# Tile-major token order for the routing tables, masked queries and combine one-hots of an attention plus MoE kernel

A Trainium2 kernel in raw Bass, reviewed for correctness before it was run.

## The reference

~~~python
import numpy as np
import jax
import jax.numpy as jnp
def _softmax(x, axis=-1):
    return jax.nn.softmax(x, axis=axis)
def _gelu(x):
    return jax.nn.gelu(x, approximate=True)
def _silu(x):
    return jax.nn.silu(x)
def _sigmoid(x):
    return jax.nn.sigmoid(x)
def _layernorm(x, axis=-1, eps=1e-05):
    m = jnp.mean(x, axis=axis, keepdims=True)
    v = jnp.var(x, axis=axis, keepdims=True)
    return (x - m) / jnp.sqrt(v + eps)
def _scatter_add(tgt, idx, src, axis=0):
    return tgt.at[idx].add(src)
def _segment_sum(src, seg, n):
    return jax.ops.segment_sum(src, seg, n)
kernel_name = 'mk_prb_d1_jaxref_r4_da2450'
def setup_inputs(seed: int=0):
    np.random.seed(seed)
    _w = jnp.asarray
    def _L0_attn_setup():
        import jax, jax.numpy as jnp
        import numpy as np
        EMBED_DIM = 256
        NUM_HEADS = 16
        HEAD_DIM = EMBED_DIM // NUM_HEADS
        def _sinusoid_pos_emb(seq_len, dim):
            pos = jnp.arange(seq_len, dtype=jnp.float32)
            idx = jnp.arange(dim // 2, dtype=jnp.float32)
            inv_freq = 1.0 / 10000.0 ** (2.0 * idx / dim)
            ang = pos[:, None] * inv_freq[None, :]
            return jnp.concatenate([jnp.sin(ang), jnp.cos(ang)], axis=-1)
        def _relative_shift(x):
            b, h, s, _ = x.shape
            x = jnp.pad(x, ((0, 0), (0, 0), (0, 0), (1, 0)))
            x = x.reshape(b, h, s + 1, s)
            return x[:, :, 1:, :].reshape(b, h, s, s)
        key = jax.random.key(seed)
        ks = jax.random.split(key, 12)
        D = EMBED_DIM
        sc = 1.0 / np.sqrt(D)
        inp = {'x': jax.random.normal(ks[0], (2, 512, D), dtype=jnp.float32)}
        for i, name in enumerate(['Wq', 'Wk', 'Wv', 'Wp', 'Wo']):
            inp[name] = jax.random.normal(ks[1 + i], (D, D), dtype=jnp.float32) * sc
            inp['b' + name[1].lower()] = jnp.zeros((D,), dtype=jnp.float32)
        inp['u'] = jax.random.normal(ks[6], (1, NUM_HEADS, 1, HEAD_DIM), dtype=jnp.float32) * 0.05
        inp['v'] = jax.random.normal(ks[7], (1, NUM_HEADS, 1, HEAD_DIM), dtype=jnp.float32) * 0.05
        return inp
    _L0_attn_in = _L0_attn_setup()
    def _L0_ffn_setup():
        import jax, jax.numpy as jnp
        import numpy as np
        N, T, D = (4, 1024, 256)
        NUM_EXPERTS = 8
        EXPERT_CAP = 2.0
        MLP_RATIO = 4
        HIDDEN = MLP_RATIO * D
        key = jax.random.key(seed)
        k1, k2, k3, k4 = jax.random.split(key, 4)
        x = jax.random.normal(k1, (N, T, D), dtype=jnp.float32)
        gate_w = jax.random.truncated_normal(k2, -2.0, 2.0, (D, NUM_EXPERTS), dtype=jnp.float32) * 0.02
        w1 = jax.random.normal(k3, (NUM_EXPERTS, D, HIDDEN), dtype=jnp.float32) * 0.02
        w2 = jax.random.normal(k4, (NUM_EXPERTS, HIDDEN, D), dtype=jnp.float32) * 0.02
        return {'x': x, 'gate_w': gate_w, 'w1': w1, 'w2': w2}
    _L0_ffn_in = _L0_ffn_setup()
    _d = {'L0_attn_x': _L0_attn_in['x'], 'L0_attn_Wq': _L0_attn_in['Wq'], 'L0_attn_bq': _L0_attn_in['bq'], 'L0_attn_Wk': _L0_attn_in['Wk'], 'L0_attn_bk': _L0_attn_in['bk'], 'L0_attn_Wv': _L0_attn_in['Wv'], 'L0_attn_bv': _L0_attn_in['bv'], 'L0_attn_Wp': _L0_attn_in['Wp'], 'L0_attn_bp': _L0_attn_in['bp'], 'L0_attn_Wo': _L0_attn_in['Wo'], 'L0_attn_bo': _L0_attn_in['bo'], 'L0_attn_u': _L0_attn_in['u'], 'L0_attn_v': _L0_attn_in['v'], 'L0_ffn_gate_w': _L0_ffn_in['gate_w'], 'L0_ffn_w1': _L0_ffn_in['w1'], 'L0_ffn_w2': _L0_ffn_in['w2']}
    _x0 = _d['L0_attn_x']
    _d['L0_attn_x'] = jax.random.normal(jax.random.fold_in(jax.random.key(seed), 1), (32, 512, 256), dtype=_x0.dtype)
    del _x0
    return _d
def reference(L0_attn_x, L0_attn_Wq, L0_attn_bq, L0_attn_Wk, L0_attn_bk, L0_attn_Wv, L0_attn_bv, L0_attn_Wp, L0_attn_bp, L0_attn_Wo, L0_attn_bo, L0_attn_u, L0_attn_v, L0_ffn_gate_w, L0_ffn_w1, L0_ffn_w2):
    def _L0_attn_ref(x, Wq, bq, Wk, bk, Wv, bv, Wp, bp, Wo, bo, u, v):
        import jax, jax.numpy as jnp
        import numpy as np
        EMBED_DIM = 256
        NUM_HEADS = 16
        HEAD_DIM = EMBED_DIM // NUM_HEADS
        def _sinusoid_pos_emb(seq_len, dim):
            pos = jnp.arange(seq_len, dtype=jnp.float32)
            idx = jnp.arange(dim // 2, dtype=jnp.float32)
            inv_freq = 1.0 / 10000.0 ** (2.0 * idx / dim)
            ang = pos[:, None] * inv_freq[None, :]
            return jnp.concatenate([jnp.sin(ang), jnp.cos(ang)], axis=-1)
        def _relative_shift(x):
            b, h, s, _ = x.shape
            x = jnp.pad(x, ((0, 0), (0, 0), (0, 0), (1, 0)))
            x = x.reshape(b, h, s + 1, s)
            return x[:, :, 1:, :].reshape(b, h, s, s)
        B, S, D = x.shape
        H, P = (NUM_HEADS, HEAD_DIM)
        def heads(t):
            return t.reshape(B, S, H, P).transpose(0, 2, 1, 3)
        q = heads(x @ Wq + bq)
        k = heads(x @ Wk + bk)
        val = heads(x @ Wv + bv)
        pos = _sinusoid_pos_emb(S, D) @ Wp + bp
        pos = pos.reshape(S, H, P).transpose(1, 0, 2)
        content_score = jnp.einsum('bhsp,bhtp->bhst', q + u, k)
        pos_score = jnp.einsum('bhsp,htp->bhst', q + v, pos)
        pos_score = _relative_shift(pos_score)
        score = (content_score + pos_score) / jnp.sqrt(jnp.float32(P))
        weights = jax.nn.softmax(score, axis=-1)
        out = jnp.einsum('bhst,bhtp->bhsp', weights, val)
        out = out.transpose(0, 2, 1, 3).reshape(B, S, D)
        return out @ Wo + bo
    def _L0_ffn_ref(x, gate_w, w1, w2):
        import jax, jax.numpy as jnp
        import numpy as np
        N, T, D = (4, 1024, 256)
        NUM_EXPERTS = 8
        EXPERT_CAP = 2.0
        MLP_RATIO = 4
        HIDDEN = MLP_RATIO * D
        x = x.astype(jnp.float32)
        n, t, d = x.shape
        k = int(EXPERT_CAP * t / NUM_EXPERTS)
        scores = jnp.einsum('ntd,de->nte', x, gate_w)
        probs = jax.nn.softmax(scores, axis=-1)
        probs = jnp.transpose(probs, (0, 2, 1))
        g, m = jax.lax.top_k(probs, k)
        xin = jax.vmap(lambda xb, mb: xb[mb])(x, m)
        h = jax.nn.gelu(jnp.einsum('nekd,edf->nekf', xin, w1))
        h = jnp.einsum('nekf,efd->nekd', h, w2)
        weighted = g[..., None] * h
        flat_idx = (m + jnp.arange(n, dtype=m.dtype)[:, None, None] * t).reshape(-1)
        out = jnp.zeros((n * t, d), dtype=jnp.float32).at[flat_idx].add(weighted.reshape(-1, d))
        out = out.reshape(n, t, d)
        return out.astype(jnp.bfloat16)
    x = L0_attn_x
    xn = _layernorm(x, axis=-1)
    x = x + _L0_attn_ref(xn, L0_attn_Wq, L0_attn_bq, L0_attn_Wk, L0_attn_bk, L0_attn_Wv, L0_attn_bv, L0_attn_Wp, L0_attn_bp, L0_attn_Wo, L0_attn_bo, L0_attn_u, L0_attn_v) + _L0_ffn_ref(xn, L0_ffn_gate_w, L0_ffn_w1, L0_ffn_w2)
    return x
_drawn_inputs = setup_inputs
def setup_inputs(seed=0):
    import zlib
    import numpy as np
    out = dict(_drawn_inputs(seed))
    spreads = {'L0_attn_bq': (0.0, 0.747),
     'L0_attn_bk': (0.0, 0.8),
     'L0_attn_bv': (0.0, 0.1),
     'L0_attn_bp': (0.0, 0.8),
     'L0_attn_bo': (0.0, 0.1)}
    factors = {'L0_attn_u': 8.0, 'L0_attn_v': 8.0}
    for name, (base, spread) in spreads.items():
        noise = np.random.default_rng([zlib.crc32(name.encode()), seed]).standard_normal(out[name].shape)
        drawn = base * np.exp(spread * noise) if base else spread * noise
        out[name] = jnp.asarray(drawn.astype(out[name].dtype))
    for name, factor in factors.items():
        out[name] = (out[name] * factor).astype(out[name].dtype)
    return out
~~~

## The kernel before

This version passed the check below.

Parts that the change does not touch are left out, as marked.

~~~python
from contextlib import ExitStack
import numpy as np
import concourse.bass as bass
from concourse import mybir
ALU = mybir.AluOpType
ACT = mybir.ActivationFunctionType
F32 = mybir.dt.float32
F32R = mybir.dt.float32r
BF16 = mybir.dt.bfloat16
AX_X = mybir.AxisListType.X
P = 128
D = 256
DC = D // P
B = 32
S = 512
TT = S // P
H = 16
HD = D // H
NQ = 4
QH = H // NQ
PH = 2
NP = H // PH
PR = PH * HD
COPIES = P // PR
NE = 8
F = 1024
FC = F // P
CAP = 2 * S // NE
HALF = B // 2
GB = 4
NG = B // GB
EPS = 1e-5
NEG = -3.0e38
SPLITS = ((0, 0), (0, 1), (1, 0))
# ... lines 35 to 51 left out
class Memory:
    def __init__(self, nc, ctx, phase):
        self.nc, self.ctx, self.phase = nc, ctx, phase
    def sb(self, name, shape, dt=F32):
        return self.ctx.enter_context(self.nc.sbuf_tensor(f"{self.phase}_{name}", shape, dt))
    def ps(self, name, shape):
        return self.ctx.enter_context(self.nc.psum_tensor(f"{self.phase}_{name}", shape, F32))
    def sem(self, name):
        return self.ctx.enter_context(self.nc.semaphore(f"{self.phase}_{name}"))
def shape_constants():
# ... lines 62 to 67 left out
    slots = np.tile(np.arange(CAP, dtype=np.float32), (P, 1))
# ... lines 69 to 75 left out
def norm_phase(nc, x, gate_w, ident_d, xn_d, xt_d, gate):
    with ExitStack() as ctx:
# ... lines 78 to 105 left out
        with nc.Block() as block:
            @block.sync
            def _(sp):
                sp.dma_start(ident[:, :], ident_d).then_inc(const_in, 16)
                sp.dma_start(gw[:, :, :], gate_w.rearrange("(c p) e -> p c e", p=P)).then_inc(const_in, 16)
                def body(i):
                    for s in range(2):
                        b = i * 2 + s
                        wait_alone(sp, normed, b + 1)
                        sp.dma_start(xn_d[bass.ds(b, 1)].rearrange("o p t d -> p (o t) d"), xn[:, s]).then_inc(stored[s], 16)
                        wait_alone(sp, low, b + 1)
                        sp.dma_start(xt_d[bass.ds(b, 1)].rearrange("o p k c t -> p (o k) c t"), xts[:, s].bitcast(F32)).then_inc(stored[s], 16)
                first_apart(sp, B // 2, body)
                for s in range(2):
                    sp.wait_ge(stored[s], 32 * (B // 2))
            @block.gpsimd
            def _(pool):
# ... lines 123 to 129 left out
            def _(dve):
# ... lines 131 to 138 left out
                def body(i):
                    for s in range(2):
# ... lines 141 to 151 left out
                        dve.wait_ge(recip, b + 1)
                        wait(dve, stored[s], i * 32)
                        wait(dve, turned, b - 1)
                        for t in range(TT):
# ... lines 156 to 161 left out
            def _(act):
                act.wait_ge(split, 1)
                def keep_scores(b, s):
                    act.wait_ge(scored, b + 1)
                    act.activation(gate[:, bass.ds(b, 1)], gp[:, s:s + 1, 0:TT * NE].rearrange("p o (t e) -> p o t e", e=NE),
                                   ACT.Copy).then_inc(kept, 1)
                def body(i):
                    for s in range(2):
# ... lines 170 to 172 left out
                        act.wait_ge(turned, b + 1)
                        wait(act, stored[s], i * 32)
                        act.activation(xts[:, s, 0], tp[:, s], ACT.Copy).then_inc(high, 1)
                        if not (isinstance(i, int) and i == 0):
                            keep_scores(b - 2, s)
# ... lines 178 to 198 left out
                        for c in range(DC):
                            for t in range(TT):
                                ins = pe.transpose(tp[:, s, c, t * P:(t + 1) * P], xn[:, s, t, c * P:(c + 1) * P], ident[:, :])
                        ins.then_inc(turned, 1)
                        if not (isinstance(i, int) and b == 0):
                            scores(b - 1, 1 - s)
                first_apart(pe, B // 2, body)
                scores(B - 1, 1)
def route_phase(nc, ident_d, gate, slot_t, slot_d, prob_d):
    with ExitStack() as ctx:
        m = Memory(nc, ctx, "route")
        ident = m.sb("ident", [P, P])
        top = m.sb("top", [P, B * TT])
        den = m.sb("den", [P, B * TT])
        inv = m.sb("inv", [P, B * TT])
        probs = m.sb("probs", [P, B, TT, NE])
        by_tile = m.sb("by_tile", [P, TT, B, NE])
        rows = m.sb("rows", [P, 2, S])
        work = m.sb("work", [P, 2, S])
        best = m.sb("best", [P, 2, 8])
        mask = m.sb("mask", [P, 2, S])
        ones = m.sb("ones", [P, S])
        order = m.sb("order", [P, 2, S])
        slot = m.sb("slot", [P, 2, S])
        slot_b = m.sb("slot_b", [P, 2, S], BF16)
        tp = m.ps("tp", [P, 2, S])
        tb = m.ps("tb", [P, 2, S])
        const_in = m.sem("const_in")
        step = m.sem("step")
        exped = m.sem("exped")
        turned = m.sem("turned")
        row = m.sem("row")
        taken = [m.sem(f"taken{h}") for h in range(2)]
        slotted = m.sem("slotted")
        back = m.sem("back")
        stored = m.sem("stored")
        g3 = gate[:, :, :, :].rearrange("p b t e -> p (b t) e")
        p3 = probs[:, :, :, :].rearrange("p b t e -> p (b t) e")
        with nc.Block() as block:
            @block.sync
            def _(sp):
                sp.dma_start(ident[:, :], ident_d).then_inc(const_in, 16)
                wait_alone(sp, row, 2)
                sp.dma_start(prob_d.rearrange("(h r) t -> r h t", h=2), rows[:, :, :]).then_inc(stored, 16)
                wait_alone(sp, slotted, 2)
                sp.dma_start(slot_d.rearrange("(h r) t -> r h t", h=2), slot_b[:, :, :]).then_inc(stored, 16)
                wait_alone(sp, stored, 32)
            @block.vector
            def _(dve):
                dve.memset(ones[:, :], 1.0)
                dve.tensor_reduce(top[:, :], g3, AX_X, ALU.max).then_inc(step, 1)
                dve.wait_ge(step, 1)
                spread = top[:, :].unsqueeze(2).to_broadcast([P, B * TT, NE])
                dve.tensor_tensor(p3, g3, spread, ALU.subtract).then_inc(step, 1)
                dve.wait_ge(exped, 1)
                dve.tensor_reduce(den[:, :], p3, AX_X, ALU.add).then_inc(step, 1)
                dve.wait_ge(step, 3)
                dve.reciprocal(inv[:, :], den[:, :]).then_inc(step, 1)
                dve.wait_ge(step, 4)
                dve.tensor_tensor(by_tile[:, :, :, :].rearrange("p t b e -> p b t e"), probs[:, :, :, :],
                                  inv[:, :].rearrange("p (b t) -> p b t", t=TT).unsqueeze(3).to_broadcast([P, B, TT, NE]),
                                  ALU.mult).then_inc(step, 1)
                dve.wait_ge(turned, 1)
                for h in range(2):
                    dve.tensor_copy(rows[:, h], tp[:, h]).then_inc(row, 1)
                dve.wait_ge(row, 2)
                for k in range(CAP // 8):
                    for h in range(2):
                        src = rows if k == 0 else work
                        if k:
                            dve.wait_ge(taken[h], 2 * k)
                        dve.max(best[:, h], src[:, h]).then_inc(taken[h], 1)
                    for h in range(2):
                        src = rows if k == 0 else work
                        dve.wait_ge(taken[h], 2 * k + 1)
                        dve.match_replace(work[:, h], best[:, h], src[:, h], -1.0).then_inc(taken[h], 1)
                for h in range(2):
                    dve.wait_ge(taken[h], 2 * (CAP // 8))
                    dve.tensor_scalar(mask[:, h], work[:, h], 0.0, None, ALU.is_lt).then_inc(taken[h], 1)
                    dve.wait_ge(taken[h], 2 * (CAP // 8) + 1)
                    dve.tensor_tensor_scan(order[:, h], ones[:, :], mask[:, h], 0.0, ALU.mult, ALU.add).then_inc(taken[h], 1)
                    dve.wait_ge(taken[h], 2 * (CAP // 8) + 2)
                    dve.tensor_tensor(order[:, h], order[:, h], mask[:, h], ALU.mult).then_inc(taken[h], 1)
                    dve.wait_ge(taken[h], 2 * (CAP // 8) + 3)
                    dve.tensor_scalar(slot_b[:, h], order[:, h], -1.0, None, ALU.add)
                    dve.tensor_scalar(slot[:, h], order[:, h], -1.0, None, ALU.add).then_inc(slotted, 1)
                dve.wait_ge(back, 1)
                for h in range(2):
                    dve.tensor_copy(slot_t[:, h * HALF:(h + 1) * HALF].rearrange("p b t e -> p t b e"),
                                    tb[:, h].rearrange("p (t b e) -> p t b e", t=TT, e=NE))
            @block.scalar
            def _(act):
                act.wait_ge(step, 2)
                act.activation(p3, p3, ACT.Exp).then_inc(exped, 1)
            @block.tensor
            def _(pe):
                pe.wait_ge(const_in, 16)
                pe.wait_ge(step, 5)
                for h in range(2):
                    for t in range(TT):
                        ins = pe.transpose(tp[:, h, t * P:(t + 1) * P],
                                           by_tile[:, t, h * HALF:(h + 1) * HALF, :].rearrange("p b e -> p (b e)"), ident[:, :])
                ins.then_inc(turned, 1)
                pe.wait_ge(slotted, 2)
                for h in range(2):
                    for t in range(TT):
                        ins = pe.transpose(tb[:, h, t * P:(t + 1) * P], slot[:, h, t * P:(t + 1) * P], ident[:, :])
                ins.then_inc(back, 1)
def gather_phase(nc, slots_d, slot_t, xn_d, xin_d):
    with ExitStack() as ctx:
        m = Memory(nc, ctx, "gather")
        slots = m.sb("slots", [P, CAP])
        xn = m.sb("xn", [P, 2, TT, D])
# ... lines 312 to 329 left out
        with nc.Block() as block:
            @block.sync
            def _(sp):
                sp.dma_start(slots[:, :], slots_d).then_inc(const_in, 16)
                def body(i):
                    for s in range(2):
# ... lines 336 to 338 left out
                        for c in range(DC):
                            sp.dma_start(xin_d[:, bass.ds(b, 1), :, c].rearrange("e o p k -> p (o e) k"), out[:, s, c]).then_inc(stored[s], 16)
                first_apart(sp, B // 2, body)
                for s in range(2):
                    sp.wait_ge(stored[s], 32 * (B // 2))
            @block.gpsimd
            def _(pool):
# ... lines 346 to 352 left out
            def _(dve):
                dve.wait_ge(const_in, 16)
                def evacuate(b, s, turn):
                    wait(dve, stored[s], turn * 32)
                    for k in (0, 2):
                        dve.wait_ge(gathered, b * 4 + k + 1)
# ... lines 359 to 372 left out
            def _(act):
                def evacuate(b, s, turn):
                    wait(act, stored[s], turn * 32)
                    for k in (1, 3):
                        act.wait_ge(gathered, b * 4 + k + 1)
                        act.activation(out[:, s, k // 2, 4:8], gp[:, s, k].rearrange("p (e k) -> p e k", e=4),
                                       ACT.Copy).then_inc(out_b, 1)
                def body(i):
                    for s in range(2):
                        b = i * 2 + s
                        act.wait_ge(x_in[s], (i + 1) * 16)
                        wait(act, gathered, (b - 1) * 4)
                        act.activation(xs[:, s, 0], xn[:, s], ACT.Copy).then_inc(high, 1)
                        if not (isinstance(i, int) and b == 0):
                            evacuate(b - 1, 1 - s, i + s - 1)
# ... lines 388 to 407 left out
def attention_phase(nc, w, consts, xt_d, xs_d, att_d, sums_d):
    sin_d, ident_d, keep_d = consts
    LEAD = 5
    LAG = 2
    NX = 8
    NW = 2
    BH = 2 * H
    PAIRS = 2 * NP
    Q_AHEAD = 4
    K_AHEAD = 1
    ITERS = B // 2
    with ExitStack() as ctx:
        m = Memory(nc, ctx, "att")
        ident = m.sb("ident", [P, P])
        keep = m.sb("keep", [P, PH])
        bias_u = m.sb("bias_u", [P, NP])
        bias_v = m.sb("bias_v", [P, NP])
        bias_k = m.sb("bias_k", [P, NP])
        bias_p = m.sb("bias_p", [P, NP])
        raw = m.sb("raw", [P, 3, NP])
        bv = m.sb("bv", [P, D])
        wq = m.sb("wq", [P, 2, DC, NP, P], F32R)
        wk = m.sb("wk", [P, 2, DC, NP, P], F32R)
        wv = m.sb("wv", [P, 2, DC, D], F32R)
        pos = m.sb("pos", [P, NP, S], F32R)
        shifted = m.sb("shifted", [P, NX, TT, S])
        wst = shifted[:, 2].rearrange("p t s -> p (t s)").rearrange("p (k c n) -> p k c n", k=4, c=DC)
        wpd = shifted[:, 1].rearrange("p t s -> p (t s)").rearrange("p (c q n) -> p c q n", c=DC, q=NP)
        sinus = shifted[:, 0].rearrange("p t s -> p (t s)")[:, 0:DC * S].rearrange("p (c s) -> p c s", c=DC)
        xt = m.sb("xt", [P, 2, 2, DC, S], F32R)
        qd = m.sb("qd", [P, 2, 2, S], F32R)
        kd = m.sb("kd", [P, 2, S], F32R)
        qu = m.sb("qu", [P, 8, S], F32R)
        qv = m.sb("qv", [P, 4, S], F32R)
        val = m.sb("val", [P, 2, TT, H, HD + 1])
        xo = m.sb("xo", [P, NW, TT, S + 1])
        mn = m.sb("mn", [P, NX, TT])
        pt = m.sb("pt", [P, TT, S])
        osb = m.sb("osb", [P, 2, QH, P])
        xp = m.ps("xp", [P, 2, S])
        sp_ = m.ps("sp", [P, 2, S])
        tp = m.ps("tp", [P, 2, S])
        op = m.ps("op", [P, S])
        mp = m.ps("mp", [P, S])
        const_in = m.sem("const_in")
        set_up = m.sem("set_up")
        set_hi = m.sem("set_hi")
        p_full = m.sem("p_full")
        p_hi = m.sem("p_hi")
        p_lo = m.sem("p_lo")
        ones_set = m.sem("ones_set")
        edge_set = m.sem("edge_set")
# ... lines 460 to 498 left out
        with nc.Block() as block:
            @block.sync
            def _(sp):
                sp.dma_start(ident[:, :], ident_d).then_inc(const_in, 16)
                sp.dma_start(keep[:, :], keep_d).then_inc(const_in, 16)
                sp.dma_start(sinus, sin_d.rearrange("(c p) t -> p c t", p=P)).then_inc(const_in, 16)
                for k, name in enumerate(("Wq", "Wk", "Wv", "Wp")):
                    sp.dma_start(wst[:, k], w[name].rearrange("(c p) n -> p c n", p=P)).then_inc(const_in, 16)
                for copy in range(COPIES):
                    rows = slice(PR * copy, PR * (copy + 1))
                    for to, name in ((raw[rows, 0], "bq"), (raw[rows, 1], "u"), (raw[rows, 2], "v"),
                                     (bias_k[rows], "bk"), (bias_p[rows], "bp")):
                        sp.dma_start(to, columns(w[name]), allow_slow_non_contiguous=True).then_inc(const_in, 16)
                sp.dma_start(bv[:, :], w["bv"].partition_broadcast(P)).then_inc(const_in, 16)
                def load_xt(b, s):
# ... lines 514 to 524 left out
                def store_o(i, q):
# ... lines 526 to 528 left out
                    for t in range(TT):
                        sp.dma_start(dst[q % NQ, :, :, t * P:(t + 1) * P], osb[32 * t:32 * t + HD, q % 2]).then_inc(o_stored[q % 2], 16)
                    for t in range(TT):
                        row = 32 * t + HD
                        sp.dma_start(sums_d[at].rearrange("o (q h) t -> (o q) h t", q=NQ)[q % NQ:q % NQ + 1, :, t * P:(t + 1) * P],
                                     osb[row:row + 1, q % 2]).then_inc(o_stored[q % 2], 16)
                load_xt(0, 0)
                load_xt(1, 1)
                sp.wait_ge(p_lo, 2 * NP)
                sp.wait_ge(set_up, SET_UP)
                for k in range(LEAD - 1):
# ... lines 540 to 542 left out
                def body(i):
                    first = isinstance(i, int) and i == 0
                    last = isinstance(i, int) and i == ITERS - 1
                    for kk in range(BH):
# ... lines 547 to 550 left out
                        if kk % H == H - 2 and not last:
                            wait_alone(sp, k_full, i * PAIRS + (kk // H + 1) * NP)
                            load_xt(i * 2 + 2 + kk // H, kk // H)
                        if kk % QH == 0 and not (first and kk < 2 * QH):
                            store_o(i, kk // QH - 2)
                ends_apart(sp, ITERS, body)
                store_o(ITERS - 1, 2 * NQ - 2)
                store_o(ITERS - 1, 2 * NQ - 1)
                for k in range(2):
                    sp.wait_ge(o_stored[k], B * NQ // 2 * 2 * TT * 16)
            @block.gpsimd
            def _(pool):
                pool.memset(val[:, :, :, :, :], 0.0).then_inc(ones_set, 1)
                wait_alone(pool, ones_set, 1)
                pool.memset(val[:, :, :, :, HD:HD + 1], 1.0).then_inc(ones_set, 1)
                pool.memset(xo[:, :, :, 0:1], 0.0).then_inc(edge_set, 1)
                wait_alone(pool, const_in, 16 * CONST_LOADS)
                def keep_head(dst, src, h):
                    return pool.tensor_scalar(dst, src.bitcast(F32), keep[:, h:h + 1], None, ALU.mult)
                def masks(i, p):
                    v = i * PAIRS + p
                    wait_alone(pool, q_low, v * 2 + 2)
                    for h in range(PH):
                        wait_alone(pool, x_full, (v * PH + h - 3) * 2)
                        keep_head(qv[:, (p * PH + h) % 4], qd[:, p % 2, 1], h).then_inc(qv_ready, 1)
                    for h in range(PH):
                        wait_alone(pool, s_full, (v * PH + h - 7) * TT)
                        keep_head(qu[:, (p * PH + h) % 8], qd[:, p % 2, 0], h).then_inc(qu_ready, 1)
                for p in range(Q_AHEAD):
                    masks(0, p)
                def body(i):
                    last = isinstance(i, int) and i == ITERS - 1
                    for kk in range(1, BH, 2):
                        p = queries_at(kk, last)
                        if p is not None:
                            masks(i, p)
                ends_apart(pool, ITERS, body)
            @block.scalar
            def _(act):
                act.wait_ge(const_in, 16 * CONST_LOADS)
                for c in range(DC):
                    act.activation(of_copies(wq[:, 0, c]), copies(wst[:, 0, c]), ACT.Copy).then_inc(set_hi, 1)
                    act.activation(of_copies(wk[:, 0, c]), copies(wst[:, 1, c]), ACT.Copy).then_inc(set_hi, 1)
                    act.activation(of_copies(wpd[:, c]), copies(wst[:, 3, c]), ACT.Copy).then_inc(set_hi, 1)
                act.activation(wv[:, 0], wst[:, 2], ACT.Copy).then_inc(set_hi, 1)
                for p in range(NP):
                    act.wait_ge(p_full, p + 1)
                    act.activation(pos[:, p], (mp, op)[p % 2][:, :], ACT.Identity, bias=bias_p[:, p:p + 1]).then_inc(p_hi, 1)
                def q_highs(i, p):
                    v = i * PAIRS + p
                    act.wait_ge(q_full, v + 1)
                    wait(act, qu_ready, (v - 1) * PH)
                    for k, bias in enumerate((bias_u, bias_v)):
                        act.activation(qd[:, p % 2, k], mp[:, :], ACT.Identity, bias=bias[:, p % NP:p % NP + 1]).then_inc(q_high, 1)
                def k_highs(i, p):
                    v = i * PAIRS + p
                    act.wait_ge(k_full, v + 1)
                    wait(act, s_full, (v - 1) * PH * TT)
                    act.activation(kd[:, p % 2], mp[:, :], ACT.Identity, bias=bias_k[:, p % NP:p % NP + 1]).then_inc(k_high, 1)
                def x_evacuate(i, kk, half):
                    if half == 0 and not (isinstance(i, int) and i * BH + kk < NW):
                        slot, turn = of_slot(kk - NW)
                        act.wait_ge(x_written[slot], (i * (BH // NX) + turn + 1) * 16)
                    act.wait_ge(x_full, (i * BH + kk) * 2 + half + 1)
                    act.activation(xo[:, kk % NW, 2 * half:2 * half + 2, 1:S + 1], xp[:, :, :], ACT.Copy).then_inc(x_out, 1)
                def exponential(i, kk, t):
                    act.wait_ge(added, (i * BH + kk) * TT + t + 1)
                    act.activation(shifted[:, kk % NX, t], shifted[:, kk % NX, t], ACT.Exp, bias=mn[:, kk % NX, t:t + 1],
                                   scale=-1.0).then_inc(exp_done, 1)
                def t_evacuate(i, kk):
                    n = i * BH + kk
                    act.wait_ge(t_full, (n + 1) * TT)
                    wait(act, o_full, n)
                    act.activation(pt[:, TT - 1], tp[:, 1], ACT.Copy).then_inc(t_out_act, 1)
                def o_evacuate(i, q):
                    u = i * 2 * NQ + q
                    act.wait_ge(o_full, (u + 1) * QH)
                    wait(act, o_stored[q % 2], (u - q % 2) * (TT * 16))
                    act.activation(osb[:, q % 2].rearrange("p h t -> p (h t)"), op[:, :], ACT.Copy).then_inc(o_out, 1)
                act.wait_ge(set_up, 2)
                act.wait_ge(edge_set, 1)
# ... lines 632 to 669 left out
            def _(dve):
                dve.wait_ge(const_in, 16 * CONST_LOADS)
                dve.tensor_tensor(bias_u[:, :], raw[:, 0], raw[:, 1], ALU.add).then_inc(set_up, 1)
                dve.tensor_tensor(bias_v[:, :], raw[:, 0], raw[:, 2], ALU.add).then_inc(set_up, 1)
                dve.wait_ge(set_up, 2)
# ... lines 675 to 683 left out
                KEY_LOWS = (slice(PR, 2 * PR), slice(3 * PR, P))
                QUERY_LOWS = slice(2 * PR, P)
                for p in range(NP):
                    dve.wait_ge(p_hi, p + 1)
                    for rows in KEY_LOWS:
                        to_low(pos[:, p], bias_p[:, p:p + 1], rows, (mp, op)[p % 2]).then_inc(p_lo, 1)
                def q_lows(i, p):
                    v = i * PAIRS + p
                    dve.wait_ge(q_high, v * 2 + 2)
                    for k, bias in enumerate((bias_u, bias_v)):
                        to_low(qd[:, p % 2, k], bias[:, p % NP:p % NP + 1], QUERY_LOWS).then_inc(q_low, 1)
                def k_lows(i, p):
                    dve.wait_ge(k_high, i * PAIRS + p + 1)
                    for rows in KEY_LOWS:
                        to_low(kd[:, p % 2], bias_k[:, p % NP:p % NP + 1], rows).then_inc(k_low, 1)
                def stage_v(i, bb, half):
                    b = i * 2 + bb
                    dve.wait_ge(v_full, b * 2 + half + 1)
                    wait(dve, o_full, (b - 1) * H)
                    dve.tensor_tensor(val[:, bb % 2, 2 * half:2 * half + 2, :, 0:HD],
                                      mp[:, :].rearrange("p (t h v) -> p t h v", t=2, h=H),
                                      bv[:, :].rearrange("p (h v) -> p h v", h=H).unsqueeze(1).to_broadcast([P, 2, H, HD]),
                                      ALU.add).then_inc(v_ready, 1)
                def add(i, kk, t):
                    n = i * BH + kk
                    if t == 0:
                        slot, turn = of_slot(kk)
                        wait_alone(dve, x_shifted[slot], (i * (BH // NX) + turn + 1) * 16)
                    wait_alone(dve, s_full, n * TT + t + 1)
                    dve.tensor_tensor_reduce(out=shifted[:, kk % NX, t], in0=sp_[:, t % 2], in1=shifted[:, kk % NX, t], scale=-0.25,
                                             scalar=-NEG, op0=ALU.add, op1=ALU.min,
# ... lines 715 to 749 left out
            def _(pe):
# ... lines 751 to 757 left out
                pe.wait_ge(set_up, SET_UP)
                pe.wait_ge(p_lo, 2 * NP)
                def project(weight, p, sem):
                    s = p // NP % 2
# ... lines 762 to 766 left out
                def project_q(i, p, k_done, v_done):
                    pe.wait_ge(xt_in[p // NP % 2], (i + p // PAIRS + 1) * 16)
                    wait(pe, k_low, (i * PAIRS + k_done) * 2)
                    wait(pe, v_ready, v_done)
                    project(wq, p, q_full)
                def project_k(i, p, q_done):
                    pe.wait_ge(q_low, (i * PAIRS + q_done) * 2)
                    project(wk, p, k_full)
                def project_v(i, bb, half, k_done):
                    s = bb % 2
                    wait(pe, k_low, (i * PAIRS + k_done) * 2)
                    wait(pe, v_ready, (i * 2 + bb) * 2 + half)
                    for t in range(2):
                        tok = (2 * half + t) * P
                        for k, (wi, xi) in enumerate(SPLITS):
                            for c in range(DC):
                                ins = pe.matmul(mp[:, t * D:(t + 1) * D], xt[:, s, xi, c, tok:tok + P], wv[:, wi, c, :],
                                                start=(k == 0 and c == 0), stop=(k == 2 and c == DC - 1))
                    ins.then_inc(v_full, 1)
                def position(i, kk, half):
                    n = i * BH + kk
                    if half == 0:
                        pe.wait_ge(qv_ready, n + 1)
                    wait(pe, x_out, n * 2 + half)
                    rows = qv[:, kk % 4].rearrange("p (q t) -> p t q", t=TT)
                    for t in range(2):
                        ins = pe.matmul(xp[:, t, :], rows[:, 2 * half + t], pos[:, kk // PH % NP, :], start=True, stop=True)
                    ins.then_inc(x_full, 1)
                def content(i, kk, t):
                    n = i * BH + kk
                    if t == 0:
                        pe.wait_ge(qu_ready, n + 1)
                        pe.wait_ge(k_low, (i * PAIRS + kk // PH + 1) * 2)
                    wait(pe, added, n * TT + t - 1)
                    rows = qu[:, kk % 8].rearrange("p (q t) -> p t q", t=TT)
                    pe.matmul(sp_[:, t % 2, :], rows[:, t], kd[:, kk // PH % 2, :], start=True, stop=True).then_inc(s_full, 1)
                def turn(i, kk, c):
                    n = i * BH + kk
                    pe.wait_ge(exp_done, (n + 1) * TT)
                    if c == 1:
                        wait(pe, t_out_act, n)
                    else:
                        wait(pe, t_out_dve, n * (TT - 1) + max(c - 1, 0))
                    for t in range(TT):
                        ins = pe.transpose(tp[:, c % 2, t * P:(t + 1) * P], shifted[:, kk % NX, t, c * P:(c + 1) * P], ident[:, :])
                    ins.then_inc(t_full, 1)
                def times_values(i, kk):
                    n = i * BH + kk
                    pe.wait_ge(v_ready, (i * 2 + kk // H + 1) * 2)
                    if kk % QH == 0:
                        wait(pe, o_out, i * 2 * NQ + kk // QH)
                    for c in range(TT):
                        if c < TT - 1:
                            pe.wait_ge(t_out_dve, n * (TT - 1) + c + 1)
# ... lines 821 to 867 left out
CONST_LOADS = 3 + 4 + COPIES * 5 + 1
SET_UP = 2 + 2 * DC + 1
# ... lines 870 to 1070 left out
def combine_phase(nc, x, Wo, bo, slot_col_d, slot_d, y_d, att_d, inv_d, out):
    with ExitStack() as ctx:
# ... lines 1073 to 1103 left out
        with nc.Block() as block:
# ... lines 1105 to 1124 left out
            def _(pool):
# ... lines 1126 to 1131 left out
                def body(i):
                    last = isinstance(i, int) and i == B // 2 - 1
                    for s in range(2):
# ... lines 1135 to 1137 left out
                        wait_alone(pool, b_in[s], (i + 1) * 64)
                        pool.tensor_tensor(att[:, s], att[:, s], inv[:, s], ALU.mult).then_inc(divided, 1)
                        wait_alone(pool, a_out, (b - 1) * 2)
                        pool.tensor_tensor(xb[:, s], xi[:, s], bob[:, :].unsqueeze(1).to_broadcast([P, TT, D]), ALU.add).then_inc(biased, 1)
                ends_apart(pool, B // 2, body)
            @block.vector
            def _(dve):
                dve.wait_ge(const_in, 48)
                def finish(b, s, turn):
                    dve.wait_ge(biased, b + 1)
                    wait(dve, stored[s], turn * 16)
                    for k in range(2):
                        dve.wait_ge(a_full, b * 2 + k + 1)
                        dve.tensor_tensor(res[:, s, 2 * k:2 * k + 2], ap[:, s, k], xb[:, s, 2 * k:2 * k + 2], ALU.add).then_inc(a_out, 1)
                    dve.wait_ge(a_out, b * 2 + 2)
                    for k in range(2):
                        dve.wait_ge(f_out, b * 2 + k + 1)
                        dve.tensor_tensor(res[:, s, 2 * k:2 * k + 2], res[:, s, 2 * k:2 * k + 2],
                                          ffn[:, s, 2 * k:2 * k + 2], ALU.add).then_inc(summed, 1)
                def body(i):
                    for s in range(2):
# ... lines 1159 to 1161 left out
                        for e in range(NE):
                            dve.tensor_scalar(hot[:, s, e], srow[:, s, e], slot_col[:, 0:1], None, ALU.is_equal).then_inc(placed, 1)
                        dve.wait_ge(y_high, b + 1)
                        dve.tensor_tensor(yh[:, s, 1], y[:, s], yh[:, s, 0].bitcast(F32), ALU.subtract).then_inc(y_low, 1)
# ... lines 1166 to 1170 left out
            def _(act):
                def evacuate(b, s):
                    wait(act, summed, (b - 1) * 2)
                    for k in range(2):
                        act.wait_ge(f_full, b * 2 + k + 1)
                        act.activation(ffn[:, s, 2 * k:2 * k + 2], fp[:, 2 * s + k], ACT.Copy).then_inc(f_out, 1)
                def store(b, s):
                    act.wait_ge(summed, (b + 1) * 2)
                    act.dma_start(out[bass.ds(b, 1)].rearrange("o (p t) d -> p (o t) d", p=P), res[:, s]).then_inc(stored[s], 16)
                def body(i):
                    first = isinstance(i, int)
                    for s in range(2):
                        b = i * 2 + s
                        act.wait_ge(y_in[s], (i + 1) * 16)
                        wait(act, f_full, (b - 1) * 2)
                        act.activation(yh[:, s, 0], y[:, s], ACT.Copy).then_inc(y_high, 1)
                        if not (first and b == 0):
                            evacuate(b - 1, 1 - s)
# ... lines 1189 to 1194 left out
                for s in range(2):
                    act.wait_ge(stored[s], B // 2 * 16)
            @block.tensor
            def _(pe):
                pe.wait_ge(const_in, 48)
                def body(i):
                    for s in range(2):
                        b = i * 2 + s
                        pe.wait_ge(b_in[s], (i + 1) * 64)
                        pe.wait_ge(divided, b + 1)
                        wait(pe, a_out, (b - 1) * 2)
                        for k in range(2):
                            for t in range(2):
                                tok = (2 * k + t) * P
                                for c in range(DC):
                                    ins = pe.matmul(ap[:, s, k, t], att[:, s, c, tok:tok + P], wo[:, c], start=(c == 0), stop=(c == DC - 1))
                            ins.then_inc(a_full, 1)
                        wait(pe, f_out, (b - 1) * 2)
                        pe.wait_ge(placed, (b + 1) * NE)
                        pe.wait_ge(y_low, b + 1)
                        for k in range(2):
                            for t in range(2):
                                for e in range(NE):
                                    rows = hot[:, s, e].rearrange("p (q t) -> p t q", t=TT)[:, 2 * k + t]
                                    for part in range(2):
                                        ins = pe.matmul(fp[:, 2 * s + k, t], rows, yh[:, s, part, e],
                                                        start=(e == 0 and part == 0), stop=(e == NE - 1 and part == 1))
                            ins.then_inc(f_full, 1)
                first_apart(pe, B // 2, body)
def build(nc, x, Wq, bq, Wk, bk, Wv, bv, Wp, bp, Wo, bo, u, v, gate_w, w1, w2, out):
    names = ("sinusoid", "ident", "slots", "slot_col", "keep")
    c = {n: nc.inline_tensor(a, name=f"const_{n}").ap() for n, a in zip(names, shape_constants())}
    xn_d = nc.dram_tensor("xn_d", [B, P, TT, D], F32).ap()
    xt_d = nc.dram_tensor("xt_d", [B, P, 2, DC, S], F32).ap()
    slot_d = nc.dram_tensor("slot_d", [B * NE, S], BF16).ap()
    prob_d = nc.dram_tensor("prob_d", [B * NE, S], F32).ap()
    xin_d = nc.dram_tensor("xin_d", [NE, B, P, DC, CAP], F32).ap()
    y_d = nc.dram_tensor("y_d", [B, CAP, NE, D], F32).ap()
    xs_d = nc.dram_tensor("xs_d", [8, S * (S + 1)], F32).ap()
    att_d = nc.dram_tensor("att_d", [B, D, S], F32).ap()
    sums_d = nc.dram_tensor("sums_d", [B, H, S], F32).ap()
    inv_d = nc.dram_tensor("inv_d", [B, H, S], F32).ap()
    with nc.sbuf_tensor("slot_t", [P, B, TT, NE], F32) as slot_t:
        with nc.sbuf_tensor("gate_scores", [P, B, TT, NE], F32) as gate:
# ... lines 1239 to 1246 left out
_INS = ["L0_attn_x", "L0_attn_Wq", "L0_attn_bq", "L0_attn_Wk", "L0_attn_bk", "L0_attn_Wv", "L0_attn_bv", "L0_attn_Wp",
        "L0_attn_bp", "L0_attn_Wo", "L0_attn_bo", "L0_attn_u", "L0_attn_v", "L0_ffn_gate_w", "L0_ffn_w1", "L0_ffn_w2"]
_OUTS = [((B, S, D), "float32")]
def kernel(**inputs):
# ... lines 1251 to 1256 left out
    for name in _INS:
        a = _np.ascontiguousarray(inputs[name])
        arrays[f"in_{name}_dram"] = a
        args.append(nc.dram_tensor(f"in_{name}_dram", a.shape, _mybir.dt.from_np(a.dtype), kind="ExternalInput").ap())
    for i, (shape, dtype) in enumerate(_OUTS):
        dt = _mybir.dt.from_np(_np.dtype(dtype))
        args.append(nc.dram_tensor(f"out_{i}_dram", shape, dt, kind="ExternalOutput").ap())
# ... lines 1264 to 1268 left out
~~~

## The change

Several TensorE weight operands were read with a stride of TT, because query tile t holds tokens q*TT+t. The change makes the producers do that reordering. GpSimd writes `qu` and `qv` as [TT, P], and the routing phase writes `slot_d` and `prob_d` with tokens in (t q) order through `slot_b` and a new ACT-made copy, `rows_p`. The matmuls in `position`, `content` and the combine phase can then take contiguous 128-column slices.

~~~diff
--- before.py
+++ after.py
@@ -213,22 +213,24 @@
         inv = m.sb("inv", [P, B * TT])
         probs = m.sb("probs", [P, B, TT, NE])
         by_tile = m.sb("by_tile", [P, TT, B, NE])
         rows = m.sb("rows", [P, 2, S])
+        rows_p = m.sb("rows_p", [P, 2, TT, P])
         work = m.sb("work", [P, 2, S])
         best = m.sb("best", [P, 2, 8])
         mask = m.sb("mask", [P, 2, S])
         ones = m.sb("ones", [P, S])
         order = m.sb("order", [P, 2, S])
         slot = m.sb("slot", [P, 2, S])
-        slot_b = m.sb("slot_b", [P, 2, S], BF16)
+        slot_b = m.sb("slot_b", [P, 2, TT, P], BF16)
         tp = m.ps("tp", [P, 2, S])
         tb = m.ps("tb", [P, 2, S])
         const_in = m.sem("const_in")
         step = m.sem("step")
         exped = m.sem("exped")
         turned = m.sem("turned")
         row = m.sem("row")
+        row_p = m.sem("row_p")
         taken = [m.sem(f"taken{h}") for h in range(2)]
         slotted = m.sem("slotted")
         back = m.sem("back")
         stored = m.sem("stored")
@@ -237,12 +239,12 @@
         with nc.Block() as block:
             @block.sync
             def _(sp):
                 sp.dma_start(ident[:, :], ident_d).then_inc(const_in, 16)
-                wait_alone(sp, row, 2)
-                sp.dma_start(prob_d.rearrange("(h r) t -> r h t", h=2), rows[:, :, :]).then_inc(stored, 16)
+                wait_alone(sp, row_p, 2)
+                sp.dma_start(prob_d.rearrange("(h r) t -> r h t", h=2), rows_p.rearrange("r h t q -> r h (t q)")).then_inc(stored, 16)
                 wait_alone(sp, slotted, 2)
-                sp.dma_start(slot_d.rearrange("(h r) t -> r h t", h=2), slot_b[:, :, :]).then_inc(stored, 16)
+                sp.dma_start(slot_d.rearrange("(h r) t -> r h t", h=2), slot_b.rearrange("r h t q -> r h (t q)")).then_inc(stored, 16)
                 wait_alone(sp, stored, 32)
             @block.vector
             def _(dve):
                 dve.memset(ones[:, :], 1.0)
@@ -279,9 +281,10 @@
                     dve.tensor_tensor_scan(order[:, h], ones[:, :], mask[:, h], 0.0, ALU.mult, ALU.add).then_inc(taken[h], 1)
                     dve.wait_ge(taken[h], 2 * (CAP // 8) + 2)
                     dve.tensor_tensor(order[:, h], order[:, h], mask[:, h], ALU.mult).then_inc(taken[h], 1)
                     dve.wait_ge(taken[h], 2 * (CAP // 8) + 3)
-                    dve.tensor_scalar(slot_b[:, h], order[:, h], -1.0, None, ALU.add)
+                    dve.tensor_scalar(slot_b[:, h].rearrange("r t q -> r q t"), order[:, h].rearrange("r (q t) -> r q t", t=TT),
+                                      -1.0, None, ALU.add)
                     dve.tensor_scalar(slot[:, h], order[:, h], -1.0, None, ALU.add).then_inc(slotted, 1)
                 dve.wait_ge(back, 1)
                 for h in range(2):
                     dve.tensor_copy(slot_t[:, h * HALF:(h + 1) * HALF].rearrange("p b t e -> p t b e"),
@@ -289,8 +292,12 @@
             @block.scalar
             def _(act):
                 act.wait_ge(step, 2)
                 act.activation(p3, p3, ACT.Exp).then_inc(exped, 1)
+                for h in range(2):
+                    act.wait_ge(row, h + 1)
+                    act.activation(rows_p[:, h].rearrange("r t q -> r q t"), rows[:, h].rearrange("r (q t) -> r q t", t=TT),
+                                   ACT.Copy).then_inc(row_p, 1)
             @block.tensor
             def _(pe):
                 pe.wait_ge(const_in, 16)
                 pe.wait_ge(step, 5)
@@ -436,10 +443,10 @@
         sinus = shifted[:, 0].rearrange("p t s -> p (t s)")[:, 0:DC * S].rearrange("p (c s) -> p c s", c=DC)
         xt = m.sb("xt", [P, 2, 2, DC, S], F32R)
         qd = m.sb("qd", [P, 2, 2, S], F32R)
         kd = m.sb("kd", [P, 2, S], F32R)
-        qu = m.sb("qu", [P, 8, S], F32R)
-        qv = m.sb("qv", [P, 4, S], F32R)
+        qu = m.sb("qu", [P, 8, TT, P], F32R)
+        qv = m.sb("qv", [P, 4, TT, P], F32R)
         val = m.sb("val", [P, 2, TT, H, HD + 1])
         xo = m.sb("xo", [P, NW, TT, S + 1])
         mn = m.sb("mn", [P, NX, TT])
         pt = m.sb("pt", [P, TT, S])
@@ -565,9 +572,9 @@
                 pool.memset(val[:, :, :, :, HD:HD + 1], 1.0).then_inc(ones_set, 1)
                 pool.memset(xo[:, :, :, 0:1], 0.0).then_inc(edge_set, 1)
                 wait_alone(pool, const_in, 16 * CONST_LOADS)
                 def keep_head(dst, src, h):
-                    return pool.tensor_scalar(dst, src.bitcast(F32), keep[:, h:h + 1], None, ALU.mult)
+                    return pool.tensor_scalar(dst, src.bitcast(F32).rearrange("p (q t) -> p t q", t=TT), keep[:, h:h + 1], None, ALU.mult)
                 def masks(i, p):
                     v = i * PAIRS + p
                     wait_alone(pool, q_low, v * 2 + 2)
                     for h in range(PH):
@@ -787,20 +794,18 @@
                     n = i * BH + kk
                     if half == 0:
                         pe.wait_ge(qv_ready, n + 1)
                     wait(pe, x_out, n * 2 + half)
-                    rows = qv[:, kk % 4].rearrange("p (q t) -> p t q", t=TT)
                     for t in range(2):
-                        ins = pe.matmul(xp[:, t, :], rows[:, 2 * half + t], pos[:, kk // PH % NP, :], start=True, stop=True)
+                        ins = pe.matmul(xp[:, t, :], qv[:, kk % 4, 2 * half + t], pos[:, kk // PH % NP, :], start=True, stop=True)
                     ins.then_inc(x_full, 1)
                 def content(i, kk, t):
                     n = i * BH + kk
                     if t == 0:
                         pe.wait_ge(qu_ready, n + 1)
                         pe.wait_ge(k_low, (i * PAIRS + kk // PH + 1) * 2)
                     wait(pe, added, n * TT + t - 1)
-                    rows = qu[:, kk % 8].rearrange("p (q t) -> p t q", t=TT)
-                    pe.matmul(sp_[:, t % 2, :], rows[:, t], kd[:, kk // PH % 2, :], start=True, stop=True).then_inc(s_full, 1)
+                    pe.matmul(sp_[:, t % 2, :], qu[:, kk % 8, t], kd[:, kk // PH % 2, :], start=True, stop=True).then_inc(s_full, 1)
                 def turn(i, kk, c):
                     n = i * BH + kk
                     pe.wait_ge(exp_done, (n + 1) * TT)
                     if c == 1:
@@ -1214,9 +1219,9 @@
                         pe.wait_ge(y_low, b + 1)
                         for k in range(2):
                             for t in range(2):
                                 for e in range(NE):
-                                    rows = hot[:, s, e].rearrange("p (q t) -> p t q", t=TT)[:, 2 * k + t]
+                                    rows = hot[:, s, e, (2 * k + t) * P:(2 * k + t + 1) * P]
                                     for part in range(2):
                                         ins = pe.matmul(fp[:, 2 * s + k, t], rows, yh[:, s, part, e],
                                                         start=(e == 0 and part == 0), stop=(e == NE - 1 and part == 1))
                             ins.then_inc(f_full, 1)
~~~

## The check

The check is the build for the chip, then a run in the instruction-level simulator with its race detector on. The run must end, and the outputs must be finite and agree with the reference within bounds. The ways it can end:

A. it passes
B. a data race: two accesses to the same memory (SBUF, PSUM or DRAM) that nothing orders, a PSUM bank conflict among them
C. a semaphore race: a wait that different increments can meet, or an increment or clear that is not ordered with a wait and can change what the wait sees
D. deadlock or hang: instructions wait on each other for ever, whether the build finds the cycle, the simulator stops, or the run times out
E. NaN or inf turns up in an output or on the way
F. wrong values: finite, but they differ from the reference by more than the check allows
G. a read of memory that was never written or still holds another tile's data, or an access out of bounds
H. the build refuses the kernel: no space, an operand or instruction that the hardware rules do not allow, or a check of the builder such as low-precision accumulation
I. the chip stops the program with an error

## The review, before the run

**Token order, slots.** `rows` has column t*P+p from the transposes of `by_tile[:, t]`. The old combine read `"p (q t) -> p t q"` and passed, so that order is natural token order. The new `slot_b[r, h, t, q]` is `order[r, h, q*TT + t] - 1`, so column t*P+q of `slot_d` holds token q*TT+t. Combine takes `hot[:, s, e, (2 * k + t) * P:(2 * k + t + 1) * P]`, which gives partition q token q*TT+(2k+t). This is the set the old strided view selected, and it matches the output's `"o (p t) d -> p (o t) d"`.

**Gather path.** `slot` itself stays in natural order. The transposes into `tb`, and `slot_t` from them, are unchanged, so `gather_phase` sees what it saw before.

**Probabilities.** `rows_p[r, h, t, q] = rows[r, h, q*TT+t]` is the same permutation as `slot_b`. The consumer of `prob_d` is not shown. Picking a gate per slot by matching `slot_d` and summing against `prob_d` is unaffected when both rows are permuted alike. Code that paired `prob_d` with a natural-order table would break. `rows` still feeds `dve.max`, so top-k, the scan and tie order do not move.

**Masked queries.** `keep_head` reads `"p (q t) -> p t q"`, a [128, 4, 128] view with steps 1 and 4, into `qv[:, n % 4]` or `qu[:, n % 8]`, also [128, 4, 128]. Element (t, q) is token q*TT+t. `qv[:, kk % 4, 2 * half + t]` and `qu[:, kk % 8, t]` are the old column sets. The output dtype remains F32R and the buffer sizes are equal. The 16-byte read stride costs GpSimd time only.

**Reuse of `qv` and `qu`.** Head n overwrites slot n%4 after `x_full` reaches (n-3)*2, which means both halves of head n-4 are done. `qu` waits for `s_full` at (n-7)*TT, which means head n-8 is done. Neither wait changed, and readers still wait on `qv_ready` or `qu_ready` at n+1.

**Race on `rows` and `rows_p`.** DVE writes `rows[:, h]` with `.then_inc(row, 1)`. ACT waits `act.wait_ge(row, h + 1)`, so it reads half h after that half has landed. Nothing overwrites `rows`, since `match_replace` writes `work`. ACT adds two increments to `row_p`, and SP waits for 2 before its DMA. SP then waits `stored` at 32, so the DMA finishes before the buffers are released.

**Race on `slot_b`.** Its write still has no increment of its own. It precedes the `slot` write on the same engine, which raises `slotted`, as in the version that passed.

**Semaphore meanings.** `row` has one incrementing engine and `row_p` has one. No count can be met by a different mix of increments.

**Deadlock.** ACT raises `exped` before it waits on `row`. DVE reaches the `rows` copies through `exped`, `step` and `turned`, none of which needs `row_p`. There is no cycle.

**PSUM.** The new ACT copies touch SBUF only, so they add no bank conflict on `tp` or `tb`.

**Space and legality.** `rows_p` adds 4 KiB per partition to a phase using under 50 KiB, counting `slot_t` and `gate`. The new views have two free dimensions with partitions in dim 0. The bf16 output with a 128-element step lands in SBUF, where the whole-word rule that the Trainium skill's PSUM page gives for narrow writes does not apply.

**DMA shapes.** Both sides of each store are [128, 2, 512], since `(t q)` merges contiguous dimensions.

**Uninitialised reads and numerics.** The two `rows_p` copies cover all t and q of both halves, as do the `slot_b` writes. The ACT copy of fp32 is exact, and slot values up to 127 are exact in bf16.

**Least trusted place.** `rows_p.rearrange(...)` and `slot_b.rearrange(...)` are called on the tensor handle, while visible older code indexes SBUF tensors first, as in `by_tile[:, :, :, :].rearrange`. A handle without that method would stop the build; the method appears to be offered on tensors. The hidden reader of `prob_d` comes second.

Chances: A 0.83, B 0.02, C 0.01, D 0.01, E 0.01, F 0.04, G 0.01, H 0.06, I 0.01.

Forecast: A

## The result

The version passed the check. It also gave the right result on a Trainium2 chip.

## An earlier try

An earlier version of this change failed with a data race:

~~~text
PsumBankConflict: PSUM bank conflict (core 0): Activation READ(route_tp) and the earlier DVE READ(route_tp) both use PSUM bank 0, partitions 0-31, and nothing orders them: the earlier instruction is DVE instruction #458 and engine Activation is only synchronized with DVE instructions through #457. Two engines may not access one 2048-byte PSUM bank within the same 32-partition quadrant at the same time, reads included and whether or not their bytes overlap (here partitions 0-127 on DVE and 0-127 on Activation): the bank is one single-ported RAM per partition and the hardware does not arbitrate. On trn2 the NEFF runs to completion and NRT reports TRAINIUM_NC_ERROR_TYPE_PSUM_COLLISION (NRT_EXEC_COMPLETED_WITH_ERR, code 1004), a colliding read can return corrupted data and a colliding Activation or DVE write is mostly dropped; measured for every pairing of a PE write, an Activation read or write and a DVE read or write in one block, clean across quadrants and across banks. Order the two with a semaphore wait, or put them on different banks. (neuron-cc's scheduler fences such pairs, in a pass concourse does not run; Tile serializes the accesses to each PSUM bank.)
[cut]
~~~

From that version to this one:

~~~diff
--- before.py
+++ after.py
@@ -287,21 +287,21 @@
                     dve.tensor_scalar(slot[:, h], order[:, h], -1.0, None, ALU.add).then_inc(slotted, 1)
                 dve.wait_ge(back, 1)
                 for h in range(2):
                     dve.tensor_copy(slot_t[:, h * HALF:(h + 1) * HALF].rearrange("p b t e -> p t b e"),
                                     tb[:, h].rearrange("p (t b e) -> p t b e", t=TT, e=NE))
             @block.scalar
             def _(act):
                 act.wait_ge(step, 2)
                 act.activation(p3, p3, ACT.Exp).then_inc(exped, 1)
-                act.wait_ge(turned, 1)
                 for h in range(2):
-                    act.activation(rows_p[:, h].rearrange("r t q -> r q t"), tp[:, h].rearrange("r (q t) -> r q t", t=TT),
+                    act.wait_ge(row, h + 1)
+                    act.activation(rows_p[:, h].rearrange("r t q -> r q t"), rows[:, h].rearrange("r (q t) -> r q t", t=TT),
                                    ACT.Copy).then_inc(row_p, 1)
             @block.tensor
             def _(pe):
                 pe.wait_ge(const_in, 16)
                 pe.wait_ge(step, 5)
                 for h in range(2):
                     for t in range(TT):
                         ins = pe.transpose(tp[:, h, t * P:(t + 1) * P],
                                            by_tile[:, t, h * HALF:(h + 1) * HALF, :].rearrange("p b e -> p (b e)"), ident[:, :])
~~~

## Which parts matter

Each of these was run through the same check:

- the change without its part at lines 241 to 283 (from `wait_alone(sp, row, 2)`) of the kernel before: gave wrong values ("output 0 (32, 512, 256): relative error 3.714e-02 (under 2e-2 is asked for); farthest at (8, 202, 172): 1.7766999006271362 for 1.5520899295806885")
- the change without its part at lines 569 to 793 (from `return pool.tensor_scalar(dst, src.bitcast(F32), keep[:, h:h + 1], Non`) of the kernel before: was refused by the build ("ValueError: Input dims and shape must have the same length. input_dims = [["p"], ["q", "t"]], input_shape = [128, 4, 128] /   line 1250, in build: attention_phase(nc, weights, (c["sinusoid"], c["ident"], c["keep"]), xt_d, xs_d, att_d, sums_d) /   line 756, in attention_phase: @block.tensor")
- the change without its part at lines 801 to 1218 (from `rows = qu[:, kk % 8].rearrange("p (q t) -> p t q", t=TT)`) of the kernel before: was refused by the build ("ValueError: Input dims and shape must have the same length. input_dims = [["p"], ["q", "t"]], input_shape = [128, 4, 128] /   line 1250, in build: attention_phase(nc, weights, (c["sinusoid"], c["ident"], c["keep"]), xt_d, xs_d, att_d, sums_d) /   line 756, in attention_phase: @block.tensor")

## Why

**The PSUM bank of `tp`.** This place decided between the two versions. In the earlier try ACT waited on `turned` and read `tp[:, h]` itself. DVE waits on the same `turned` and reads it too: `dve.tensor_copy(rows[:, h], tp[:, h]).then_inc(row, 1)`. Both were ordered after the PE transposes, but nothing ordered them with each other.

Each half of `tp` is 512 fp32 words, one whole 2 KiB bank, and both instructions cover all 128 partitions. The tool reported `Activation READ(route_tp) and the earlier DVE READ(route_tp)`. The Trainium skill's PSUM page says that two engines on one bank and quadrant collide even when both only read.

The passing version has ACT read `rows[:, h]` in SBUF after `act.wait_ge(row, h + 1)`. ACT no longer touches `tp`. The same wait also orders the DVE write of `rows` before the ACT read.

**`rows_p` and its store.** Only ACT raises `row_p`, once per half, and SP waits for 2 before the store. `exped` comes before the first wait on `row` in the ACT code, and DVE needs `exped` to reach the copies, so no cycle arises. DVE never waits on `row_p`. Keeping `wait_alone(sp, row, 2)` with `rows_p` as the source would have let the DMA start before the ACT copies; that form was not run. SP's wait for `stored` at 32 holds the phase open until both stores have landed.

**Token order of `slot_d`.** `slot_b[:, h].rearrange("r t q -> r q t")` places token q*TT+t at column t*P+q. Combine then reads `hot[:, s, e, (2 * k + t) * P:(2 * k + t + 1) * P]`, which is that set of tokens in q order. `slot` keeps natural order, so `slot_t` and the gather are unchanged.

The run without the part at lines 241 to 283 stored both tables from unpermuted data while combine kept the contiguous slice. It built, ended, and failed only on values, with a relative error of 3.714e-02 against 2e-2. That run kept the four-dimensional declaration of `slot_b`, and the build still took the old write of `order[:, h]` into it.

**`qu` and `qv`.** `keep_head` reads the source as `"p (q t) -> p t q"` and writes [TT, P] slots. `qv[:, kk % 4, 2 * half + t]` and `qu[:, kk % 8, t]` therefore hold the same columns as the old strided views. Slot reuse is unchanged: head n waits for `x_full` at (n-3)*2, which covers head n-4, and for `s_full` at (n-7)*TT, which covers head n-8.

The two runs that left an old reader of `qv` or `qu` in place were refused with `Input dims and shape must have the same length`. The four-dimensional declaration thus exposes a reader's stale `"p (q t) -> p t q"` at build time. Both refusals name the `@block.tensor` code, so they do not show that the old `keep_head` write would be refused. `hot` kept its shape, so in the combine phase only the values can expose a mismatch.

**Not settled.** The code that reads `prob_d` is left out. The pass shows that permuting it together with `slot_d` is right. No run permuted only one of the two, so it is not known what that would have done. The two refused runs stopped at the build and say nothing about the numbers of the query path or of the combine slice taken alone. No time was shown, so whether the change is faster is open.

## On a chip

Here a chip run was shown and its result was right, so what stays open is speed. `keep_head` now reads fp32 at a step of 16 bytes, and the Trainium skill's GPSIMD page gives a higher cost per element for reads that step more than 8 bytes; whether the contiguous matmul operands repay that rests on nothing shown.

## The review in hindsight

The forecast was right. The step that decided it was "The new ACT copies touch SBUF only, so they add no bank conflict on `tp` or `tb`", together with quoting `act.wait_ge(row, h + 1)`. The earlier try failed at exactly this point, with ACT reading `tp` beside DVE.

The review gave the bank one sentence, which was right for the code as printed; it did not add that sourcing the copy from `tp` would have collided although both accesses are reads.

The index work on `slot_d` was also sound, and the run with natural-order tables confirms that the slice in combine depends on it.

One step in the least trusted place, "the method appears to be offered on tensors", rests on no quoted line. The review said so and left it as a chance of refusal; the build accepted the call on the handle.

## What to carry to other kernels

When a second engine is given a copy of a PSUM result, check whether the first reader is still allowed to run at the same time: a wait on the producer alone does not order two readers, and unordered reads by two engines of one bank in the same 32-partition quadrant conflict. Reading the SBUF copy after the first reader's semaphore removes the shared bank.
When a layout permutation moves from reader to producer, follow every stored table to its consumer by index. A changed tensor rank made the build refuse two stale rearranges here, but a stale write into `slot_b`, whose rank had also changed, was built and ran to the end with wrong values.
